# A change to a kernel

A Trainium2 kernel in raw Bass. Each change is traced through the code before it is run; then its result is given, and at the end why.

## The inputs

From the reference program:

~~~python
kernel_name = 'mk_conv_preact_d4_conv_nchw384_d9e6d1'
~~~

The reference program's inputs, by name, type and shape:

~~~text
x: float32 [8, 384, 32, 32]
L0_conv_w_qkv: float32 [1152, 384]
L0_conv_w_proj: float32 [384, 384]
L0_conv_b_proj: float32 [384]
L1_conv_ln1_g: float32 [384]
L1_conv_ln1_b: float32 [384]
L1_conv_Lambda: float32 [192, 2]
L1_conv_Bmat: float32 [192, 384, 2]
L1_conv_Cmat: float32 [384, 192, 2]
L1_conv_D: float32 [384]
L1_conv_log_step: float32 [192]
L1_conv_ln2_g: float32 [384]
L1_conv_ln2_b: float32 [384]
L1_conv_W_enc: float32 [768, 384]
L1_conv_W_dec: float32 [384, 384]
L2_conv_w77: float32 [384, 1, 7, 7]
L2_conv_b77: float32 [384]
L2_conv_w53: float32 [384, 1, 5, 3]
L2_conv_b53: float32 [384]
L2_conv_w35: float32 [384, 1, 3, 5]
L2_conv_b35: float32 [384]
L2_conv_w7w: float32 [384, 1, 1, 7]
L2_conv_w7h: float32 [384, 1, 7, 1]
L2_conv_w5w: float32 [384, 1, 1, 5]
L2_conv_w5h: float32 [384, 1, 5, 1]
L3_conv_Wk: float32 [384, 384]
L3_conv_Wv: float32 [384, 384]
L3_conv_Wr: float32 [384, 384]
L3_conv_Wo: float32 [384, 384]
L3_conv_ln_g: float32 [384]
L3_conv_ln_b: float32 [384]
L3_conv_w_param: float32 [384]
L3_conv_u: float32 [384]
L3_conv_conv_w: float32 [384, 384, 3, 3]
L3_conv_bn_g: float32 [384]
L3_conv_bn_b: float32 [384]
L3_conv_gamma_g: float32 [1, 384, 1, 1]
L3_conv_gamma_s: float32 [1, 384, 1, 1]
~~~

## The kernel

This version passes the check below. Parts that the changes do not touch are left out, as marked.

~~~python
from contextlib import ExitStack
import numpy as np
import concourse.bass as bass
from concourse import mybir
F32 = mybir.dt.float32
F32R = mybir.dt.float32r
ALU = mybir.AluOpType
ACT = mybir.ActivationFunctionType
AX = mybir.AxisListType
P = 128
HALF = 512
BANKS = 8
GROUPS = 32
GN_EPS = 1e-5
class Signal:
    def __init__(self, sem, per=None, head=0):
        self.sem, self.per, self.head, self.count = sem, per, head, 0
    def next(self):
        self.count += 1
        return self.sem
    def lead(self):
        self.count += self.head
        return self.sem, self.head
    def at(self, nth, i=None):
        assert self.per is None or nth <= self.per
        if i is None:
            return nth
        assert nth + self.head >= 1
        return i * self.per + nth + self.head
    def now(self, i=None):
        return self.count if i is None else i * self.per + self.count
    def start_pass(self):
        self.count = self.head
    def end_of_pass(self):
        assert self.per is None or self.count == self.head + self.per, (self.sem, self.count, self.head, self.per)
def as_f32(ap):
    return ap.bitcast(F32)
# ... lines 38 to 65 left out
        self.rstd = sb(name + "_rstd", [P, 1], F32)
        self.shift = sb(name + "_shift", [P, 1], F32)
# ... lines 68 to 100 left out
HEAD = 48
HEADS = 8
B, C, T = 8, 384, 1024
CT = C // P
def attention_layer(nc, const, x_in, x_out, w_qkv, w_proj, b_proj):
# ... lines 106 to 108 left out
    N = HEADS * UNITS
    RING, SLOTS, LAG = 4, 4, 2
# ... lines 111 to 114 left out
        first, last = h * HEAD, (h + 1) * HEAD
        edges = [first] + [e for e in (P, 2 * P) if first < e < last] + [last]
        PARTS.append([(a // P, a % P, a - first, b - a) for a, b in zip(edges, edges[1:])])
    PARTS_BY = [sum(len(parts) for parts in PARTS[:h]) for h in range(HEADS + 1)]
    ALL_PARTS = 16 * PARTS_BY[HEADS]
    LAST_HEAD = [max(h for h in range(HEADS) if any(part[0] == t for part in PARTS[h])) for t in range(CT)]
    PIECES = 4 * CT
    LATE = 2
    EARLY = PIECES - LATE
    PIECE_AT = {}
    for n in range(PIECES):
        head, part = ((0, n) if n < LATE else (3 + (n - LATE) // 2, (n - LATE) % 2))
# ... lines 127 to 134 left out
    NORMALISE_AT = [(1, 7), (1, 9), (1, 11)]
    HIGH_AT = [(1, 12), (1, 15), (2, 4)]
    LOW_AT = [(1, 13), (2, 2), (2, 7)]
    with ExitStack() as ctx:
# ... lines 139 to 145 stand in the diff
        gn = GroupNorm(nc, sb, const["turn"], "gn0")
        xin = sb("xin", [P, CT * T])
        xn_hi = sb("xn_hi", [P, CT, T], F32R)
        xn_lo = sb("xn_lo", [P, CT, T], F32R)
# ... lines 150 to 172 left out
        x_loaded, res_loaded, stored = (ctx.enter_context(nc.semaphore(n)) for n in ("x_loaded", "res_loaded", "stored"))
# ... lines 174 to 179 left out
        act_step = signal("act_step", 1, 1)
        gn_moments, gn_groups, gn_var, gn_rstd = (signal(n, 1, 1) for n in ("gn_moments", "gn_groups", "gn_var", "gn_rstd"))
# ... lines 182 to 207 left out
        TURNS = [(t, name) for t in range(CT) for name in ("k", "q", "v")] + [(t, "proj") for t in range(CT)]
# ... lines 209 to 232 left out
        def _(sp):
# ... lines 234 to 244 left out
            def stage(p, ahead, i):
                m, name, half = p // 4, ("k", "q")[p // 2 % 2], p % 2
                sp.wait_ge(qk_low.sem, qk_low.at(piece(p, ahead, i), i))
                for part, tile in (("hi", stage_hi), ("lo", stage_lo)):
                    target = staged_rows((name, part), ahead, i, m * P, (m + 1) * P)[:, cols_of(half)]
# ... lines 250 to 352 left out
        def _(act):
# ... lines 354 to 374 left out
            for n, (part, name) in enumerate(TURNS):
                act.wait_ge(turned.sem, turned.at(n + 1))
                target = proj_w[:, part, :] if name == "proj" else weights[name][0][:, part, :]
# ... lines 378 to 410 left out
        def _(dve):
# ... lines 412 to 452 left out
            def add_low(h, half, i):
                at = 64 * (h % 2)
                target = heads[at:at + HEAD, h // 2 % 2, cols_of(half)]
# ... lines 456 to 462 left out
            def divide(t, i):
                parts = 16 * PARTS_BY[LAST_HEAD[t] + 1]
# ... lines 465 to 477 left out
            for n, (t, name) in enumerate(TURNS[:SPLITS]):
                high, low = weights[name]
# ... lines 480 to 546 left out
        def _(pe):
            pe.sem_inc(*weighed.lead())
            def turn(n):
                part, name = TURNS[n]
# ... lines 551 to 732 left out
        cols = x[:, :, half * HALF:(half + 1) * HALF]
        return self.nc.vector.tensor_tensor(cols, cols, self.over_tiles(self.mean_psum[:, half, :]), ALU.subtract)
    def scalar_square(self, squares, x, half):
        cols = slice(half * HALF, (half + 1) * HALF)
# ... lines 737 to 742 left out
        cols = x[:, :, half * HALF:(half + 1) * HALF]
        return self.nc.vector.tensor_tensor(cols, cols, self.over_tiles(self.inv[:, half, :]), ALU.mult)
def s5_layer(nc, const, x_in, x_out, moments_out, w):
# ... lines 746 to 748 left out
    LN_EPS = 1e-5
# ... lines 750 to 752 left out
    RING = 4
    with ExitStack() as ctx:
        def sb(name, shape, dt=F32):
            return ctx.enter_context(nc.sbuf_tensor(name, shape, dt))
        def signal(name, per=None, head=0):
            return Signal(ctx.enter_context(nc.semaphore(name)), per, head)
# ... lines 759 to 766 left out
        gn = GroupNorm(nc, sb, const["turn"], "gn1")
        xin = sb("xin1", [P, CT * T])
        residuals = [sb(f"xres1_{n}", [P, CT, T]) for n in range(2)]
        xres = residuals[0]
# ... lines 771 to 781 left out
        gate = sb("gate1", [P, 2, HALF])
        x_sums = sb("x_sums", [P, 2, CT])
        out_sums = sb("out_sums", [P, 2, 2])
        psum = ctx.enter_context(nc.psum_tensor("psum1", [P, RING, HALF], F32))
# ... lines 786 to 788 left out
        x_loaded, res_added, stored = (ctx.enter_context(nc.semaphore(n)) for n in ("x_loaded1", "res_added1", "stored1"))
# ... lines 790 to 800 left out
        count, times, high, low, whole = u[:, 0, :].bitcast(mybir.dt.int32), u[:, 1, :], u[:, 2, :], u[:, 3, :], z[:, 0, :]
# ... lines 802 to 809 left out
        with nc.cleanup_on_exit(), ExitStack() as setup:
            lam_loaded, b_loaded, c_loaded, w_loaded, params = (nc.alloc_semaphore(n) for n in (
                "lam_loaded", "b_loaded", "c_loaded", "w_loaded", "params"))
            counted, v, s, mixed, bar, turned, kept, enc_split = (Signal(nc.alloc_semaphore(n)) for n in (
# ... lines 814 to 954 left out
        act_step = signal("act_step1")
        gn_moments, gn_groups, gn_var, gn_rstd, gn_shift = (signal(n + "1", 1) for n in (
            "gn_moments", "gn_groups", "gn_var", "gn_rstd", "gn_shift"))
# ... lines 958 to 982 left out
        out_made = signal("out_made", 2 * CT)
# ... lines 984 to 1048 left out
        def _(act):
            def group_norm(i):
# ... lines 1051 to 1055 left out
                for t in range(CT):
                    nc.scalar.activation(f1[i % 2][:, t, :], xin[:, t * T:(t + 1) * T], ACT.Identity,
                                         scale=gn.rstd[:, :], bias=gn.shift[:, :]).then_inc(normed.next(), 1)
# ... lines 1059 to 1071 left out
            def affine(at, g, b, scaled, made, i):
                for half in range(2):
                    act.wait_ge(scaled.sem, scaled.at(half + 1, i))
                    for t in range(CT):
                        nc.scalar.activation(at[:, t, cols(half)], at[:, t, cols(half)], ACT.Identity,
                                             scale=g[:, t:t + 1], bias=b[:, t:t + 1]).then_inc(made.next(), 1)
            def highs(i, half):
# ... lines 1079 to 1081 left out
                for t in range(CT):
                    nc.scalar.activation(y_hi[:, t, cols(half)], y[:, t, cols(half)], ACT.Identity,
                                         scale=rows["ln2_g"][:, t:t + 1], bias=rows["ln2_b"][:, t:t + 1]).then_inc(high_made.next(), 1)
            def wholes(i, half):
# ... lines 1086 to 1088 left out
                for t in range(CT):
                    nc.scalar.activation(residuals[i % 2][:, t, cols(half)], y[:, t, cols(half)], ACT.Identity,
                                         scale=rows["ln2_g"][:, t:t + 1], bias=rows["ln2_b"][:, t:t + 1]).then_inc(f_made.next(), 1)
            def input_sums(i):
                act.wait_ge(x_loaded, 16 * (i + 1))
                for n in range(2 * CT):
                    t, kind = n // 2, n % 2
# ... lines 1096 to 1173 left out
        def _(dve):
# ... lines 1175 to 1206 left out
            def scale(norm, at, inv_made, scaled, i):
# ... lines 1208 to 1289 left out
            def outputs(i, first, end):
                xres = residuals[i % 2]
# ... lines 1292 to 1485 left out
class LastWeights:
    CAP = 40.0
    LINEAR = ("Wk", "Wv", "Wr", "Wo")
    VECTORS = ("ln_g", "ln_b", "w_param", "u", "bn_g", "bn_b", "gamma_g", "gamma_s")
    def __init__(self, nc, ctx, w):
        def sb(name, shape):
# ... lines 1492 to 1498 stand in the diff
        self.conv_w = whole[:, linear:].rearrange("p (t a b c) -> p t a b c", t=CT, a=3, b=4)
        self.cols = {n: sb(n + "_3", [P, CT]) for n in self.VECTORS}
        self.decay, self.fade, self.cap, self.bn_scale, self.bn_minus = (
            sb(n, [P, CT]) for n in ("decay3", "fade3", "cap3", "bn_scale", "bn_minus"))
        self.top = sb("top3", [P, 1])
    def pieces(self, lin_rows, conv_rows):
        for n, name in enumerate(self.LINEAR):
# ... lines 1506 to 1512 left out
        V, cols = self.nc.vector, self.cols
# ... lines 1514 to 1517 left out
def depthwise_layer(nc, const, x_in, x_out, both, w, last):
    S = 32
# ... lines 1520 to 1524 left out
    QUADS = P // S
    WINDOW = GROUP * TAPS * ROW
    READ = WINDOW - (ROW - S)
    N = B * S
    RING = 4
    with nc.cleanup_on_exit(), ExitStack() as ctx:
        def sb(name, shape, dt=F32):
# ... lines 1532 to 1537 stand in the diff
        padded_dram = nc.dram_tensor("padded_dram", [CT * CHANNELS + LEAD], F32).ap()
        bias = sb("bias2", [P, CT])
        xt = sb("xt", [P, 2, S, B, S])
        late = last.store[:, :]
        tile, bands_end = S * N, S * N + GROUPS_T * WINDOW
        yt = [sb("dw_yt", [P, S, B, S]), late[:, 0:tile].rearrange("p (c b h) -> p c b h", c=S, b=B)]
        bands = late[:, tile:bands_end].rearrange("p (g c a r) -> p g c a r", g=GROUPS_T, c=GROUP, a=TAPS)
        xin_first = sb("dw_in", [P, RING - 2, T])
        xin = [xin_first[:, n, :] for n in range(RING - 2)] + [late[:, bands_end + n * T:bands_end + (n + 1) * T] for n in range(2)]
        rows_first, rows_second = (xt[:, n, :, :, :].rearrange("p c b h -> p (c b h)") for n in (1, 0))
        linear, block_rows = 4 * CT * C, 9 * C
# ... lines 1549 to 1551 left out
        psum = ctx.enter_context(nc.psum_tensor("psum2", [P, BANKS, 2, N], F32))
# ... lines 1553 to 1565 left out
        res_loaded = [nc.alloc_semaphore(f"dw_res_loaded{n}") for n in range(RING)]
        stored = [nc.alloc_semaphore(f"dw_stored{n}") for n in range(RING)]
# ... lines 1568 to 1605 left out
        def _(pool):
# ... lines 1607 to 1617 left out
            def load_bands(n):
# ... lines 1619 to 1623 left out
                for q in range(QUADS):
                    target = bands[q * S:(q + 1) * S, g, :, :, :].rearrange("p a b c -> p (a b c)")[:, 0:READ]
# ... lines 1626 to 1653 left out
        def _(act):
            conv_source = last.w["conv_w"].rearrange("(p m) c a b -> p m (c a b)", m=CT)
            def normalise(s):
# ... lines 1657 to 1660 left out
                nc.scalar.activation(xn[:, s % 2, :], xin[s % RING], ACT.Identity,
                                     scale=rstd[:, b:b + 1], bias=shift[:, b:b + 1]).then_inc(normed.next(), 1)
# ... lines 1663 to 1704 left out
        def _(dve):
# ... lines 1706 to 1744 left out
            for down, across, size in (("w7h", "w7w", 7), ("w5h", "w5w", 5)):
                product = crossed[:, :, 0:size, 0:size]
# ... lines 1747 to 1768 left out
        def _(pe):
# ... lines 1770 to 1791 left out
            for n, (blocks, _) in enumerate(weight_pieces):
# ... lines 1793 to 1798 left out
                for j, source in enumerate(blocks):
                    bank = psum[:, n % 4, :, :].rearrange("p c n -> p (c n)")
                    ins = nc.tensor.transpose(bank[:, j * P:(j + 1) * P], source, const["ident"])
                ins.then_inc(weight_turned.next(), 1)
def rwkv_layer(nc, const, x_in, x_out, last):
    S, LN_EPS, NEG = 32, 1e-5, -1e38
    SLOTS, BANK = 3, 6
    with ExitStack() as ctx:
        def sb(name, shape, dt=F32):
            return ctx.enter_context(nc.sbuf_tensor(name, shape, dt))
        def signal(name, per=None, head=0):
            return Signal(ctx.enter_context(nc.semaphore(name)), per, head)
        lin_w, conv_w, cols = last.lin_w, last.conv_w, last.cols
        decay, fade, top, cap, bn_scale, bn_minus = last.decay, last.fade, last.top, last.cap, last.bn_scale, last.bn_minus
        eps = sb("eps3", [P, 1])
# ... lines 1814 to 1825 stand in the diff
        to_e = sb("to_e", [P, SLOTS, T])
        num = sb("num3", [P, T + 2])
        den = sb("den3", [P, T + 2])
        gates = [(to_e[:, 0, 0:HALF]), (to_e[:, 0, HALF:T]), (to_f[:, 0, 1:1 + HALF]), (to_f[:, 0, 1 + HALF:1 + T]),
                 (to_a[:, 0, 0:HALF]), (to_a[:, 0, HALF:T])]
        psum = ctx.enter_context(nc.psum_tensor("psum3", [P, BANK, HALF], F32))
        norm_psum = ctx.enter_context(nc.psum_tensor("norm3", [P, 2, HALF], F32))
        norm = ChannelNorm(nc, to_a[:, 1, :].rearrange("p (a b) -> p a b", a=2), norm_psum, norm_psum, const["col_mean"], eps[:, :])
        ITEMS = 2 * CT
        def run(kind, first, last):
            return [(kind, n) for n in range(first, last)]
        RING = run("kv", 0, 6) + run("conv", 0, 1) + run("kv", 6, 10) + run("conv", 1, 2) + run("kv", 10, 12) + run("conv", 2, 7) + \
            run("gate", 0, 2 * CT) + run("conv", 7, 4 * CT)
        FACTOR = (1, 2, 0, 3)
        SCALAR_READS = [item for item in RING if item[0] != "conv" or item[1] % 4 == 0]
# ... lines 1841 to 1853 stand in the diff
        conv_read = signal("conv_read", len(VECTOR_READS))
        max_made = signal("max_made", ITEMS)
        gap_made = signal("gap_made", ITEMS)
        bent = signal("bent", 3 * ITEMS)
        a_exped = signal("a_exped", ITEMS)
        f_exped = signal("f_exped", ITEMS)
        e_exped = signal("e_exped", ITEMS)
# ... lines 1861 to 1863 left out
        den_made = signal("den_made", ITEMS)
        num_out = signal("num_out", ITEMS)
        den_out = signal("den_out", ITEMS)
        den_inv = signal("den_inv", ITEMS)
# ... lines 1868 to 1874 stand in the diff
        hn_made = signal("hn_made", 2 * CT)
        mixed = signal("mixed", 2 * CT)
        out_made = signal("out_made3", 2 * CT, 2 * CT)
        def half_of(ap, half):
            return ap[:, :, half * HALF:(half + 1) * HALF] if len(ap.shape) == 3 else ap[:, half * HALF:(half + 1) * HALF]
        def way(ap, backwards):
            return ap[:, ::-1] if backwards else ap
        def now(ap):
# ... lines 1883 to 1891 stand in the diff
            return RING.index((kind, n)) + 1
        def scalar_read_at(kind, n):
            return SCALAR_READS.index((kind, n)) + 1
        def side_columns(odd):
            return side[:, :].rearrange("p (a b) -> p a b", a=2)[:, :, odd::2]
# ... lines 1897 to 1913 stand in the diff
            for tile, value in ((num[:, :], 0.0), (den[:, :], 0.0), (to_f[:, 0, :], NEG), (to_f[:, 1, :], NEG), (to_f[:, 2, :], NEG)):
# ... lines 1915 to 1920 stand in the diff
            act.wait_ge(eps_made.sem, 1)
            def group_rstd(i):
                act.wait_ge(gn_var.sem, gn_var.at(1, i))
                gn.scalar_rstd(act, act_step, i, gn_rstd)
            def normalise(i):
                act.wait_ge(gn_shift.sem, gn_shift.at(1, i))
                if i is not None:
                    act.wait_ge(product.sem, product.at(filled_at("gate", 2 * CT - 1), i))
                for t in range(CT):
# ... lines 1930 to 1956 stand in the diff
                    act.wait_ge(gap_made.sem, gap_made.at(n + 1, i))
                    nc.scalar.activation(f, e, ACT.Relu, bias=fade[:, t:t + 1]).then_inc(bent.next(), 1)
                    if n > 1:
                        act.wait_ge(num_made.sem, num_made.at(n - 1, i))
                    nc.scalar.activation(a, e, ACT.Relu, scale=-1.0, bias=decay[:, t:t + 1]).then_inc(bent.next(), 1)
                    act.wait_ge(bent.sem, bent.at(3 * n + 1, i))
                    nc.scalar.activation(f, f, ACT.Exp, scale=-1.0).then_inc(f_exped.next(), 1)
                    act.wait_ge(bent.sem, bent.at(3 * n + 2, i))
                    nc.scalar.activation(a, a, ACT.Exp, scale=-1.0).then_inc(a_exped.next(), 1)
                    nc.scalar.activation(e, e, ACT.Relu, scale=-1.0, bias=cap[:, t:t + 1]).then_inc(bent.next(), 1)
                    act.wait_ge(bent.sem, bent.at(3 * n + 3, i))
                    nc.scalar.activation(e, e, ACT.Exp, scale=-1.0, bias=top[:, :]).then_inc(e_exped.next(), 1)
                def sigmoid(n):
                    if n < 4:
                        act.wait_ge(h_made.sem, h_made.at(4, i))
# ... lines 1972 to 1974 left out
                    act.wait_ge(product.sem, product.at(at, i))
                    nc.scalar.activation(gates[n], psum[:, (at - 1) % BANK, :], ACT.Sigmoid).then_inc(emptied.next(), 1)
                def inverse(n):
                    at = to_e[:, n % SLOTS, :]
                    act.wait_ge(den_out.sem, den_out.at(n + 1, i))
                    nc.scalar.activation(at, at, ACT.Ln).then_inc(act_step.next(), 1)
                    act.wait_ge(act_step.sem, act_step.now(i))
                    nc.scalar.activation(at, at, ACT.Exp, scale=-1.0).then_inc(den_inv.next(), 1)
# ... lines 1983 to 1985 left out
                for n in range(ITEMS):
# ... lines 1987 to 1990 left out
                    if n == 0:
                        keep_conv(0)
                        keep_kv(6, 4)
                    if n == 1:
                        keep_kv(10, 2)
# ... lines 1996 to 2001 stand in the diff
                            sigmoid(gate)
# ... lines 2003 to 2034 stand in the diff
            def variance(i):
                dve.wait_ge(gn_groups.sem, gn_groups.at(1, i))
                gn.vector_variance(dve, norm_psum[:, 0, 0:2], step, i, gn_var)
            def shift(i):
                dve.wait_ge(gn_rstd.sem, gn_rstd.at(1, i))
                gn.vector_shift(dve, step, i)
                dve.sem_inc(gn_shift.next(), 1)
            def mix(n, i):
                one, other, op = ((0, 2, ALU.subtract), (1, 2, ALU.add), (2, 1, ALU.subtract), (3, 1, ALU.subtract))[FACTOR[n]]
                dve.wait_ge(xp_made.sem, xp_made.at(1, i))
# ... lines 2045 to 2050 stand in the diff
            dve.wait_ge(prepared.sem, prepared.at(2))
# ... lines 2052 to 2059 stand in the diff
                    if backwards == 0:
                        dve.wait_ge(emptied.sem, emptied.at(scalar_read_at("kv", 4 * t + 1), i))
                    nc.vector.tensor_tensor_scan(
                        way(now(to_f[:, n % SLOTS, :]), backwards), decay[:, t:t + 1].broadcast_to([P, T]), way(k[:, t, :], backwards),
                        NEG, ALU.add, ALU.max).then_inc(max_made.next(), 1)
                def gap(n):
                    t, backwards = n // 2, n % 2
                    dve.wait_ge(max_made.sem, max_made.at(n + 1, i))
                    nc.vector.tensor_tensor(to_e[:, n % SLOTS, :], k[:, t, :], before(to_f[:, n % SLOTS, :], backwards),
                                            ALU.subtract).then_inc(gap_made.next(), 1)
                def den_scan(n):
                    backwards = n % 2
                    a, f = to_a[:, n % 2, :], now(to_f[:, n % SLOTS, :])
                    dve.wait_ge(f_exped.sem, f_exped.at(n + 1, i))
                    dve.wait_ge(a_exped.sem, a_exped.at(n + 1, i))
# ... lines 2075 to 2082 left out
                        dve.wait_ge(emptied.sem, emptied.at(scalar_read_at("kv", 4 * t + 3), i))
# ... lines 2084 to 2112 left out
                def both_ways(n):
                    at, ev = h[:, n // 2, :], now(to_f[:, n % SLOTS, :])
                    dve.wait_ge(step.sem, step.now(i))
                    dve.wait_ge(h_made.sem, h_made.at(n, i))
                    nc.vector.tensor_tensor(at, at, ev, ALU.add).then_inc(h_made.next(), 1)
                def sum_side(m, n):
                    at = filled_at("conv", 4 * m + n)
                    source = psum[:, (at - 1) % BANK, :].rearrange("p (a b) -> p a b", a=2)
                    if n == 1:
                        dve.wait_ge(emptied.sem, emptied.at(scalar_read_at("conv", 4 * m), i))
                    dve.wait_ge(product.sem, product.at(at, i))
                    if n != 3:
                        if n == 2:
                            dve.wait_ge(side_summed.sem, side_summed.at(4 * m + 2, i))
                        ins = nc.vector.scalar_tensor_tensor(side_columns(0), source, bn_scale[:, m:m + 1], side_columns(0), ALU.mult, ALU.add)
                        ins.then_inc(side_summed.next(), 1)
                    if n != 2:
                        if n == 3:
                            dve.wait_ge(side_summed.sem, side_summed.at(4 * m + 3, i))
                        scale = bn_minus if n == 1 else bn_scale
                        ins = nc.vector.scalar_tensor_tensor(side_columns(1), source, scale[:, m:m + 1], side_columns(1), ALU.mult, ALU.add)
# ... lines 2134 to 2147 stand in the diff
                    dve.wait_ge(summed.sem, summed.now(i))
                    nc.vector.tensor_tensor(at, at, half_of(tile[:, 2, :], half), ALU.add).then_inc(summed.next(), 1)
                maximum(0)
                gap(0)
                for n in range(ITEMS):
# ... lines 2153 to 2155 left out
                    if n + 1 < ITEMS:
                        gap(n + 1)
                    weigh_values(n)
                    if n > 0:
                        quotient(n - 1)
                    num_scan(n)
# ... lines 2162 to 2168 stand in the diff
                    if n == 1:
                        moments(i)
                    if n == 2:
                        variance(i)
                        for part in range(1, 4):
                            sum_side(0, part)
# ... lines 2175 to 2180 left out
                dve.wait_ge(h_made.sem, h_made.at(ITEMS, i))
                for half in range(2):
                    for t in range(CT):
                        n = 2 * t + half
                        at = half_of(h[:, t, :], half)
                        dve.wait_ge(emptied.sem, emptied.at(scalar_read_at("gate", n), i))
                        nc.vector.scalar_tensor_tensor(at, gates[n], 0.5, at, ALU.mult, ALU.mult).then_inc(h_made.next(), 1)
                    dve.wait_ge(h_made.sem, h_made.at(ITEMS + CT * (half + 1), i))
                    add_tiles(h, half, half_of(h[:, 0, :], half), h_summed)
                sum_side(1, 3)
                mix(0, i)
# ... lines 2192 to 2221 stand in the diff
            pe.sem_inc(*product.lead())
            def groups(i):
                pe.wait_ge(gn_moments.sem, gn_moments.at(1, i))
                gn.tensor_groups(pe, norm_psum[:, 0, 0:2], const["group_mean"]).then_inc(gn_groups.next(), 1)
            groups(None)
            with pe.Fori(0, B) as i:
                def fill(at):
                    kind, n = RING[at]
                    if at < BANK:
                        pe.wait_ge(out_made.sem, out_made.at(at + 1 - BANK, i))
                    elif RING[at - BANK] in SCALAR_READS:
                        pe.wait_ge(emptied.sem, emptied.at(SCALAR_READS.index(RING[at - BANK]) + 1, i))
                    else:
                        pe.wait_ge(conv_read.sem, conv_read.at(VECTOR_READS.index(RING[at - BANK]) + 1, i))
                    bank = psum[:, at % BANK, :]
                    if kind == "conv":
# ... lines 2238 to 2240 left out
                        if m == 0:
                            pe.wait_ge(mixes_made.sem, mixes_made.at(n % 4 + 1 - 4, i))
                        for down in range(3):
                            for t in range(CT):
                                ins = nc.tensor.matmul(bank, conv_w[:, t, down, factor, m * P:(m + 1) * P],
                                                       mixes[:, factor, t, down:down + S, :].rearrange("p a b -> p (a b)"),
# ... lines 2247 to 2258 stand in the diff
                    if RING[at] == ("conv", 10):
                        pe.wait_ge(gn_var.sem, gn_var.at(1, i))
                        for half in range(2):
                            pe.wait_ge(h_summed.sem, h_summed.at(2 * half + 2, i))
                            norm.tensor_mean(norm_psum, v[:, 0, :], half).then_inc(averaged.next(), 1)
                    if RING[at] == ("conv", 11):
                        for half in range(2):
                            pe.wait_ge(sq_summed.sem, sq_summed.at(2 * half + 2, i))
                            norm.tensor_mean(norm_psum, v[:, 0, :], half).then_inc(varied.next(), 1)
# ... lines 2268 to 2273 stand in the diff
                    if item in SCALAR_READS:
                        pe.wait_ge(emptied.sem, emptied.at(SCALAR_READS.index(item) + 1, i))
                    else:
                        pe.wait_ge(conv_read.sem, conv_read.at(VECTOR_READS.index(item) + 1, i))
                    for t in range(CT):
                        ins = nc.tensor.matmul(psum[:, (MIX + n) % BANK, :], lin_w["Wo"][:, t, m * P:(m + 1) * P],
                                               half_of(h[:, t, :], half), start=(t == 0), stop=(t == CT - 1))
                    ins.then_inc(mixed.next(), 1)
            for s in (gn_groups, product, averaged, varied, mixed):
                s.end_of_pass()
def build(nc, args, x_out):
    with ExitStack() as ctx:
# ... lines 2286 to 2291 stand in the diff
        y = x_out.rearrange("b c h w -> b c (h w)")
        x1 = nc.dram_tensor("x1", [B, C, T], F32).ap()
        x2 = nc.dram_tensor("x2", [B, C, T], F32).ap()
        x3 = nc.dram_tensor("x3", [B, C, T], F32).ap()
        attention_layer(nc, const, x, x1, args["L0_conv_w_qkv"], args["L0_conv_w_proj"], args["L0_conv_b_proj"])
        moments = ctx.enter_context(nc.sbuf_tensor("x2_moments", [P, B, 2], F32))
        s5_layer(nc, const, x1, x2, moments, {k[8:]: v for k, v in args.items() if k.startswith("L1_conv_")})
        last = LastWeights(nc, ctx, {k[8:]: v for k, v in args.items() if k.startswith("L3_conv_")})
# ... lines 2300 to 2315 left out
~~~

## The check

Each version is built for the chip and then run in the instruction-level simulator with its race detector on. The run must end, and the outputs must be finite and agree with the reference within bounds. A version can fail by a data race, a semaphore race, a deadlock, NaN or inf, wrong values, a read of memory that it has not written, or a refusal by the build. The simulator fills memory that was never written with NaN and refuses most reads of bytes that still belong to an earlier tile.

## Change 1, to the kernel above

~~~diff
--- before.py
+++ after.py
@@ -139,7 +139,8 @@
         def sb(name, shape, dt=F32):
             return ctx.enter_context(nc.sbuf_tensor(name, shape, dt))
         def signal(name, per=None, head=0):
-            return Signal(ctx.enter_context(nc.semaphore(name)), per, head)
+            const["spent"].append(nc.alloc_semaphore(name))
+            return Signal(const["spent"][-1], per, head)
         weights = {name: [sb(f"{name}_w_{part}", [P, CT, C], F32R) for part in ("hi", "lo")] for name in ("q", "k", "v")}
         proj_w = sb("proj_w", [P, CT, C])
         proj_b = sb("proj_b", [P, CT])
@@ -1492,7 +1493,9 @@
             return ctx.enter_context(nc.sbuf_tensor(name, shape, F32))
         self.nc, self.w = nc, w
         linear, conv = len(self.LINEAR) * CT * C, CT * 3 * 4 * C
+        self.store_at = (nc.sbuf_base + 31) // 32 * 32
         self.store = sb("last_weights", [P, linear + conv])
+        assert nc.sbuf_base == self.store_at + 4 * (linear + conv)
         whole = self.store[:, :]
         self.lin_w = {name: whole[:, n * CT * C:(n + 1) * CT * C].rearrange("p (t c) -> p t c", t=CT)
                       for n, name in enumerate(self.LINEAR)}
@@ -1532,6 +1535,7 @@
             return ctx.enter_context(nc.sbuf_tensor(name, shape, dt))
         def signal(name):
             return Signal(nc.alloc_semaphore(name))
+        ctx.callback(nc.clear_and_free_semaphores, const["spent"])
         moments = sb("moments2", [P, B, 2])
         var, rstd, shift = (sb(n + "2", [P, B]) for n in ("var", "rstd", "shift"))
         CHANNELS = P * TAPS * ROW
@@ -1814,12 +1818,27 @@
         eps_made, prepared = (Signal(ctx.enter_context(nc.semaphore(n))) for n in ("eps_made3", "prepared3"))
         gn = GroupNorm(nc, sb, const["turn"], "gn3")
         xin = sb("xin3", [P, CT * T])
-        xres = sb("xres3", [P, CT, T])
+        xp_hi = sb("xp_hi", [P, CT, T], F32R)
+        xp_at = (nc.sbuf_base + 31) // 32 * 32
         xp = sb("xp", [P, CT, S + 2, S + 2])
+        assert nc.sbuf_base == xp_at + 4 * CT * (S + 2) * (S + 2)
+        xp_lo = nc.alloc_sbuf_tensor_at("xp_lo", [P, CT, S + 2, S + 2], F32R, offset=xp_at)
+        k_at = (nc.sbuf_base + 31) // 32 * 32
         k = sb("k3", [P, CT, T])
+        assert nc.sbuf_base == k_at + 4 * CT * T
         v = sb("v3", [P, CT, T])
         h = k
+        mixes_at = (nc.sbuf_base + 31) // 32 * 32
         mixes = sb("mixes", [P, 4, CT, S + 2, S // 2])
+        assert nc.sbuf_base == mixes_at + 4 * 4 * CT * (S + 2) * S // 2
+        linear_at = [last.store_at + 4 * CT * C * n for n in range(4)]
+        slots = [nc.alloc_sbuf_tensor_at(f"lin_slot{n}", [P, CT, C], F32R, offset=linear_at[n]) for n in range(4)]
+        parts_kv = nc.alloc_sbuf_tensor_at("lin_parts_kv", [P, 4, CT, C], F32R, offset=mixes_at)
+        parts_r = nc.alloc_sbuf_tensor_at("lin_parts_r", [P, 2, CT, C], F32R, offset=k_at)
+        parts = {("Wk", n): parts_kv[:, n, :, :] for n in range(2)} | {("Wv", n): parts_kv[:, 2 + n, :, :] for n in range(2)} | \
+            {("Wr", n): parts_r[:, n, :, :] for n in range(2)}
+        parts_dram = {key: nc.dram_tensor(f"{key[0]}_part{key[1]}", [P, CT, C], F32).ap() for key in parts}
+        wo_dram = nc.dram_tensor("Wo_turned", [P, CT, C], F32).ap()
         side = sb("side3", [P, T])
         to_a = sb("to_a", [P, 2, T])
         to_f = sb("to_f", [P, SLOTS, T + 2])
@@ -1841,13 +1860,17 @@
         VECTOR_READS = [item for item in RING if item not in SCALAR_READS]
         MIX = len(RING)
         assert (MIX + 2 * CT) % BANK == 0
-        x_loaded, res_loaded, stored = (ctx.enter_context(nc.semaphore(n)) for n in ("x_loaded3", "res_loaded3", "stored3"))
+        x_loaded, res_copied, side_stored, out_stored = (ctx.enter_context(nc.semaphore(n)) for n in (
+            "x_loaded3", "res_copied3", "side_stored3", "out_stored3"))
+        parts_stored, k_parts_loaded, v_high_loaded, v_low_loaded, r_parts_loaded, wo_loaded = (ctx.enter_context(nc.semaphore(n)) for n in (
+            "parts_stored", "k_parts_loaded", "v_high_loaded", "v_low_loaded", "r_parts_loaded", "wo_loaded"))
+        part_high, part_low = (Signal(ctx.enter_context(nc.semaphore(n))) for n in ("part_high", "part_low"))
         xin_free = signal("xin_free3")
         framed = signal("framed")
         step = signal("step3", 10 + CT, 10)
         act_step = signal("act_step3", 1 + 2 + ITEMS, 1)
-        gn_moments, gn_groups, gn_var, gn_rstd, gn_shift, xp_made = (signal(n + "3", 1, 1) for n in (
-            "gn_moments", "gn_groups", "gn_var", "gn_rstd", "gn_shift", "xp_made"))
+        gn_moments, gn_groups, gn_var, gn_rstd, gn_shift, xp_made, xp_high, xp_low = (signal(n + "3", 1, 1) for n in (
+            "gn_moments", "gn_groups", "gn_var", "gn_rstd", "gn_shift", "xp_made", "xp_high", "xp_low"))
         mixes_made = signal("mixes_made", 4, 4)
         product = signal("product3", len(RING), len(RING))
         emptied = signal("emptied3", len(SCALAR_READS))
@@ -1868,7 +1891,8 @@
         h_made = signal("h_made", ITEMS + 2 * CT)
         side_summed = signal("side_summed", 4 * CT)
         side_bent = signal("side_bent", CT)
-        side_used = signal("side_used", CT)
+        side_scaled = signal("side_scaled", CT)
+        side_free, out_free = signal("side_free", CT, 1), signal("out_free", CT, CT)
         averaged, centred, squared, varied, inv_made, scaled = (signal(n + "3", 2) for n in (
             "averaged", "centred", "squared", "varied", "inv_made", "scaled"))
         h_summed, sq_summed = (signal(n, 4) for n in ("h_summed", "sq_summed"))
@@ -1883,9 +1907,9 @@
             return ap[:, 1:T + 1]
         def before(ap, backwards):
             return ap[:, 2:T + 2] if backwards else ap[:, 0:T]
-        def rows_of(t, half):
+        def rows_of(tile, t, half):
             top = 1 + half * S // 2
-            return xp[:, t, top:top + S // 2, 1:1 + S]
+            return tile[:, t, top:top + S // 2, 1:1 + S]
         def columns(n):
             return xp[:, :, :, n:n + S - 1:2]
         def filled_at(kind, n):
@@ -1897,17 +1921,38 @@
         block = ctx.enter_context(nc.Block())
         @block.sync
         def _(sp):
-            sp.sem_inc(stored, 16)
             sp.dma_start(xin[:, :], x_in[0:1].rearrange("a (p t) n -> p (a t n)", t=CT)).then_inc(x_loaded, 16)
+            sp.dma_start(wo_dram, last.lin_w["Wo"]).then_inc(parts_stored, 16)
+            for n, name in enumerate(("Wk", "Wv", "Wr")):
+                sp.wait_ge(part_low.sem, part_low.at(n + 1))
+                for part in range(2):
+                    sp.dma_start(parts_dram[name, part], as_f32(parts[name, part])).then_inc(parts_stored, 16)
+            sp.wait_ge(parts_stored, 16 * 7)
+            def load_k():
+                for part in range(2):
+                    sp.dma_start(as_f32(slots[part][:, :, :]), parts_dram["Wk", part]).then_inc(k_parts_loaded, 16)
+            def load_v_low():
+                sp.dma_start(as_f32(slots[3][:, :, :]), parts_dram["Wv", 1]).then_inc(v_low_loaded, 16)
+            load_k()
+            sp.dma_start(as_f32(slots[2][:, :, :]), parts_dram["Wv", 0]).then_inc(v_high_loaded, 16)
+            load_v_low()
             with sp.Fori(0, B) as i:
+                sp.dma_start(x_out[bass.ds(i, 1)].rearrange("a (p t) n -> p (a t n)", t=CT),
+                             x_in[bass.ds(i, 1)].rearrange("a (p t) n -> p (a t n)", t=CT)).then_inc(res_copied, 16)
                 sp.wait_ge(xin_free.sem, i + 1)
                 sp.dma_start(xin[:, :], x_in[bass.ds((i + 1) % B, 1)].rearrange("a (p t) n -> p (a t n)", t=CT)).then_inc(x_loaded, 16)
-                sp.wait_ge(stored, i * 16 + 16)
-                sp.dma_start(xres[:, :, :].rearrange("p t n -> p (t n)"), x_in[bass.ds(i, 1)].rearrange("a (p t) n -> p (a t n)", t=CT)).then_inc(res_loaded, 16)
-                sp.wait_ge(out_made.sem, out_made.at(2 * CT, i))
-                sp.dma_start(x_out[bass.ds(i, 1)].rearrange("a (p t) n -> p (a t n)", t=CT), xres[:, :, :].rearrange("p t n -> p (t n)")).then_inc(stored, 16)
-            sp.wait_ge(stored, 16 * B + 16)
+                sp.wait_ge(product.sem, product.at(filled_at("kv", 4 * CT - 1), i))
+                for part in range(2):
+                    sp.dma_start(as_f32(slots[part][:, :, :]), parts_dram["Wr", part]).then_inc(r_parts_loaded, 16)
+                sp.dma_start(last.lin_w["Wo"], wo_dram).then_inc(wo_loaded, 16)
+                sp.wait_ge(product.sem, product.at(filled_at("gate", 2 * CT - 1), i))
+                load_k()
+                sp.wait_ge(mixed.sem, mixed.at(2 * CT, i))
+                load_v_low()
             sp.wait_ge(x_loaded, 16 * B + 16)
+            sp.wait_ge(res_copied, 16 * B)
+            sp.wait_ge(k_parts_loaded, 32 * B + 32)
+            sp.wait_ge(v_low_loaded, 16 * B + 16)
         @block.gpsimd
         def _(pool):
             pool.memset(xp[:, :, :, :], 0.0).then_inc(framed.next(), 1)
@@ -1915,6 +1960,22 @@
                 pool.memset(tile[:, 0:1], value).then_inc(framed.next(), 1)
                 pool.memset(tile[:, T + 1:T + 2], value).then_inc(framed.next(), 1)
             pool.memset(eps[:, :], LN_EPS).then_inc(eps_made.next(), 1)
+            pool.sem_inc(*side_free.lead())
+            pool.sem_inc(*out_free.lead())
+            for i in range(B):
+                pool.wait_ge(res_copied, 16 * (i + 1))
+                for m in range(CT):
+                    target = x_out[i:i + 1].rearrange("a (p t) n -> t p (a n)", t=CT)[m]
+                    pool.wait_ge(side_scaled.sem, side_scaled.at(m + 1, i))
+                    pool.dma_start(target, side[:, :], accum_op=ALU.add).then_inc(side_stored, 16)
+                    pool.wait_ge(side_stored, 16 * (CT * i + m + 1))
+                    pool.sem_inc(side_free.sem, 1)
+                for m in range(CT):
+                    target = x_out[i:i + 1].rearrange("a (p t) n -> t p (a n)", t=CT)[m]
+                    pool.wait_ge(out_made.sem, out_made.at(2 * m + 2, i))
+                    pool.dma_start(target, v[:, m, :], accum_op=ALU.add).then_inc(out_stored, 16)
+                    pool.wait_ge(out_stored, 16 * (CT * i + m + 1))
+                    pool.sem_inc(out_free.sem, 1)
         @block.scalar
         def _(act):
             act.wait_ge(framed.sem, framed.at(11))
@@ -1930,27 +1991,39 @@
                     ins = nc.scalar.activation(xp[:, t, 1:S + 1, 1:S + 1], xin[:, t * T:(t + 1) * T].rearrange("p (a b) -> p a b", b=S),
                                                ACT.Identity, scale=gn.rstd[:, :], bias=gn.shift[:, :])
                 ins.then_inc(xp_made.next(), 1)
-                act.wait_ge(xp_made.sem, xp_made.at(1, i))
+            def keep_high(i):
+                for t in range(CT):
+                    ins = nc.scalar.activation(xp_hi[:, t, :], xin[:, t * T:(t + 1) * T], ACT.Identity, scale=gn.rstd[:, :], bias=gn.shift[:, :])
+                ins.then_inc(xp_high.next(), 1)
+                act.wait_ge(xp_high.sem, xp_high.at(1, i))
                 act.sem_inc(xin_free.sem, 1)
             nc.scalar.preload_act_table_set("natural_log_exp_and_others")
+            for name in ("Wk", "Wv", "Wr"):
+                nc.scalar.copy(parts[name, 0], last.lin_w[name]).then_inc(part_high.next(), 1)
             group_rstd(None)
             normalise(None)
+            keep_high(None)
+            act.sem_inc(*out_made.lead())
             with act.Fori(0, B) as i:
                 def keep_kv(first, count):
                     for n in range(first, first + count):
                         t = n // 4
                         act.wait_ge(product.sem, product.at(filled_at("kv", n), i))
+                        if n % 4 == 2:
+                            act.wait_ge(out_free.sem, out_free.at(t + 1 - CT, i))
                         target = half_of((k if n % 4 < 2 else v)[:, t, :], n % 2)
                         nc.scalar.copy(target, psum[:, (filled_at("kv", n) - 1) % BANK, :]).then_inc(emptied.next(), 1)
                 def keep_conv(m):
                     at = filled_at("conv", 4 * m)
-                    if m > 0:
-                        act.wait_ge(side_used.sem, side_used.at(m, i))
+                    act.wait_ge(side_free.sem, side_free.at(m, i))
                     act.wait_ge(product.sem, product.at(at, i))
                     source = psum[:, (at - 1) % BANK, :].rearrange("p (a b) -> p a b", a=2)
                     nc.scalar.activation(side_columns(0), source, ACT.Identity, scale=bn_scale[:, m:m + 1], bias=cols["bn_b"][:, m:m + 1])
                     nc.scalar.activation(side_columns(1), source, ACT.Identity,
                                          scale=bn_scale[:, m:m + 1], bias=cols["bn_b"][:, m:m + 1]).then_inc(emptied.next(), 1)
+                def scale_side(m):
+                    act.wait_ge(side_bent.sem, side_bent.at(m + 1, i))
+                    nc.scalar.activation(side[:, :], side[:, :], ACT.Copy, scale=cols["gamma_s"][:, m:m + 1]).then_inc(side_scaled.next(), 1)
                 def exps(n):
                     t = n // 2
                     a, f, e = to_a[:, n % 2, :], now(to_f[:, n % SLOTS, :]), to_e[:, n % SLOTS, :]
@@ -1996,6 +2069,7 @@
                     if n == 2:
                         group_rstd(i)
                     if n == 3:
+                        scale_side(0)
                         keep_conv(1)
                     if n == 4:
                         for gate in range(2 * CT):
@@ -2003,32 +2077,43 @@
                         nc.scalar.preload_act_table_set("natural_log_exp_and_others")
                 normalise(i)
                 inverse(ITEMS - 1)
+                keep_high(i)
                 for half in range(2):
                     act.wait_ge(centred.sem, centred.at(half + 1, i))
                     norm.scalar_square(v, h, half).then_inc(squared.next(), 1)
-                keep_conv(2)
+                scale_side(1)
                 for half in range(2):
                     act.wait_ge(varied.sem, varied.at(half + 1, i))
                     norm.scalar_log(half).then_inc(act_step.next(), 1)
                 act.wait_ge(act_step.sem, act_step.now(i))
                 for half in range(2):
                     norm.scalar_exp(half).then_inc(inv_made.next(), 1)
+                keep_conv(2)
                 for half in range(2):
                     act.wait_ge(scaled.sem, scaled.at(half + 1, i))
                     for t in range(CT):
                         at = half_of(h[:, t, :], half)
                         nc.scalar.activation(at, at, ACT.Identity, scale=cols["ln_g"][:, t:t + 1],
                                              bias=cols["ln_b"][:, t:t + 1]).then_inc(hn_made.next(), 1)
-            for s in (act_step, gn_rstd, xp_made, emptied, bent, a_exped, f_exped, e_exped, den_inv, squared, inv_made, hn_made):
+                scale_side(2)
+                for n in range(2 * CT):
+                    m, half = n // 2, n % 2
+                    act.wait_ge(mixed.sem, mixed.at(n + 1, i))
+                    nc.scalar.activation(half_of(v[:, m, :], half), psum[:, (MIX + n) % BANK, :], ACT.Copy,
+                                         scale=cols["gamma_g"][:, m:m + 1]).then_inc(out_made.next(), 1)
+            for s in (act_step, gn_rstd, xp_made, xp_high, emptied, bent, a_exped, f_exped, e_exped, den_inv, squared, inv_made, hn_made,
+                      side_scaled, out_made):
                 s.end_of_pass()
         @block.vector
         def _(dve):
+            for n, name in enumerate(("Wk", "Wv", "Wr")):
+                dve.wait_ge(part_high.sem, part_high.at(n + 1))
+                nc.vector.tensor_tensor(parts[name, 1], last.lin_w[name], as_f32(parts[name, 0]), ALU.subtract).then_inc(part_low.next(), 1)
             g0, g1, g2, minus = conv_w[:, :, :, 0, :], conv_w[:, :, :, 1, :], conv_w[:, :, :, 3, :], conv_w[:, :, :, 2, :]
             nc.vector.tensor_tensor(minus, g0, g2, ALU.add).then_inc(prepared.next(), 1)
             dve.wait_ge(prepared.sem, prepared.at(1))
             nc.vector.tensor_tensor(minus, minus, g1, ALU.subtract).then_inc(prepared.next(), 1)
             dve.wait_ge(framed.sem, framed.at(11))
-            dve.sem_inc(*out_made.lead())
             def moments(i):
                 dve.wait_ge(x_loaded, 16 if i is None else i * 16 + 32)
                 gn.vector_moments(dve, xin[:, :], step, i, gn_moments)
@@ -2045,6 +2130,14 @@
                 if i is not None:
                     dve.wait_ge(product.sem, product.at(filled_at("conv", 4 * (CT - 1) + n), i))
                 nc.vector.tensor_tensor(mixes[:, FACTOR[n]], columns(one), columns(other), op).then_inc(mixes_made.next(), 1)
+            def keep_low(i):
+                dve.wait_ge(xp_high.sem, xp_high.at(1, i))
+                dve.wait_ge(mixes_made.sem, mixes_made.at(4, i))
+                for t in range(CT):
+                    inner = (slice(1, S + 1), slice(1, S + 1))
+                    ins = nc.vector.tensor_tensor(xp_lo[:, t, inner[0], inner[1]], xp[:, t, inner[0], inner[1]],
+                                                  as_f32(xp_hi[:, t, :]).rearrange("p (a b) -> p a b", b=S), ALU.subtract)
+                ins.then_inc(xp_low.next(), 1)
             moments(None)
             variance(None)
             shift(None)
@@ -2052,8 +2145,10 @@
             nc.vector.scalar_tensor_tensor(g1, minus, 0.5, g1, ALU.mult, ALU.add).then_inc(prepared.next(), 1)
             dve.wait_ge(prepared.sem, prepared.at(3))
             nc.vector.tensor_scalar(minus, minus, 0.5, None, ALU.mult).then_inc(prepared.next(), 1)
+            dve.wait_ge(parts_stored, 16 * 7)
             for n in range(4):
                 mix(n, None)
+            keep_low(None)
             with dve.Fori(0, B) as i:
                 def maximum(n):
                     t, backwards = n // 2, n % 2
@@ -2134,14 +2229,9 @@
                         ins.then_inc(side_summed.next(), 1)
                     dve.wait_ge(side_summed.sem, side_summed.now(i))
                     dve.sem_inc(conv_read.next(), 1)
-                def add_side(m):
-                    if m == 0:
-                        dve.wait_ge(res_loaded, i * 16 + 16)
-                    at = xres[:, m, :]
+                def bend(m):
                     dve.wait_ge(side_summed.sem, side_summed.at(4 * m + 4, i))
                     nc.vector.scalar_tensor_tensor(side[:, :], side[:, :], 0.01, side[:, :], ALU.mult, ALU.max).then_inc(side_bent.next(), 1)
-                    dve.wait_ge(side_bent.sem, side_bent.at(m + 1, i))
-                    nc.vector.scalar_tensor_tensor(at, side[:, :], cols["gamma_s"][:, m:m + 1], at, ALU.mult, ALU.add).then_inc(side_used.next(), 1)
                 def add_tiles(tile, half, first, summed):
                     at = half_of(v[:, 0, :], half)
                     nc.vector.tensor_tensor(at, first, half_of(tile[:, 1, :], half), ALU.add).then_inc(summed.next(), 1)
@@ -2162,7 +2252,7 @@
                     if n > 0 and n % 2 == 0:
                         both_ways(n - 1)
                     if n == 3:
-                        add_side(0)
+                        bend(0)
                     if n == 4:
                         sum_side(1, 1)
                     current(n)
@@ -2192,30 +2282,23 @@
                 for half in range(2):
                     dve.wait_ge(averaged.sem, averaged.at(half + 1, i))
                     norm.vector_centre(h, half).then_inc(centred.next(), 1)
-                add_side(1)
+                bend(1)
                 for half in range(2):
                     dve.wait_ge(squared.sem, squared.at(half + 1, i))
                     add_tiles(v, half, half_of(v[:, 0, :], half), sq_summed)
                 mix(1, i)
-                sum_side(2, 1)
                 for half in range(2):
                     dve.wait_ge(inv_made.sem, inv_made.at(half + 1, i))
                     norm.vector_scale(h, half).then_inc(scaled.next(), 1)
+                sum_side(2, 1)
                 sum_side(2, 2)
                 mix(2, i)
                 sum_side(2, 3)
+                bend(2)
                 mix(3, i)
-                add_side(2)
-                for n in range(2 * CT):
-                    m, half = n // 2, n % 2
-                    dve.wait_ge(mixed.sem, mixed.at(n + 1, i))
-                    at = half_of(xres[:, m, :], half)
-                    if half == 0:
-                        dve.wait_ge(side_used.sem, side_used.at(m + 1, i))
-                    nc.vector.scalar_tensor_tensor(at, psum[:, (MIX + n) % BANK, :], cols["gamma_g"][:, m:m + 1],
-                                                                      at, ALU.mult, ALU.add).then_inc(out_made.next(), 1)
+                keep_low(i)
             for s in (step, gn_moments, gn_var, gn_shift, max_made, gap_made, kv_made, num_made, den_made, ev_made, num_out, den_out,
-                      h_made, h_summed, sq_summed, side_bent, side_used, side_summed, conv_read, mixes_made, centred, scaled, out_made):
+                      h_made, h_summed, sq_summed, side_summed, side_bent, conv_read, mixes_made, centred, scaled, xp_low):
                 s.end_of_pass()
         @block.tensor
         def _(pe):
@@ -2247,12 +2330,23 @@
                                                        start=(down == 0 and t == 0), stop=(down == 2 and t == CT - 1))
                     else:
                         m, half = (n // 4 if kind == "kv" else n // 2), n % 2
-                        weights = lin_w["Wr" if kind == "gate" else "Wk" if n % 4 < 2 else "Wv"]
-                        for t in range(CT):
-                            ins = nc.tensor.matmul(bank.rearrange("p (a b) -> p a b", b=S), weights[:, t, m * P:(m + 1) * P],
-                                                   rows_of(t, half), start=(t == 0), stop=(t == CT - 1))
+                        if (kind, n) == ("kv", 0):
+                            pe.wait_ge(k_parts_loaded, i * 32 + 32)
+                        if (kind, n) == ("kv", 2):
+                            pe.wait_ge(v_high_loaded, 16)
+                            pe.wait_ge(v_low_loaded, i * 16 + 16)
+                        if (kind, n) == ("gate", 0):
+                            pe.wait_ge(r_parts_loaded, i * 32 + 32)
+                        high, low = slots[2:4] if kind == "kv" and n % 4 >= 2 else slots[0:2]
+                        for x_low in range(2):
+                            for t in range(CT):
+                                for w in (high,) if x_low else (high, low):
+                                    moving = rows_of(xp_lo, t, half) if x_low else xp_hi[:, t, half * HALF:(half + 1) * HALF].rearrange(
+                                        "p (a b) -> p a b", b=S)
+                                    ins = nc.tensor.matmul(bank.rearrange("p (a b) -> p a b", b=S), w[:, t, m * P:(m + 1) * P], moving,
+                                                           start=(t == 0 and x_low == 0 and w is high), stop=(t == CT - 1 and x_low == 1))
                     ins.then_inc(product.next(), 1)
-                pe.wait_ge(xp_made.sem, xp_made.at(0, i))
+                pe.wait_ge(xp_low.sem, xp_low.at(0, i))
                 for at in range(len(RING)):
                     if RING[at] == ("conv", 3):
                         groups(i)
@@ -2268,6 +2362,8 @@
                     fill(at)
                 for n in range(2 * CT):
                     m, half = n // 2, n % 2
+                    if n == 0:
+                        pe.wait_ge(wo_loaded, i * 16 + 16)
                     if n < 2:
                         pe.wait_ge(hn_made.sem, hn_made.at(CT * (n + 1), i))
                     item = RING[MIX + n - BANK]
@@ -2286,6 +2382,7 @@
         tiles = {name: ctx.enter_context(nc.sbuf_tensor(name, shape, F32)) for name, shape in
                  (("ident", [P, P]), ("group_mean", [P, P]), ("col_mean", [P, P]))}
         const = {name: tile[:, :] for name, tile in tiles.items()}
+        const["spent"] = []
         const["turn"] = ctx.enter_context(nc.semaphore("turn"))
         make_constants(nc, const["ident"], const["group_mean"], const["col_mean"])
         x = args["x"].rearrange("b c h w -> b c (h w)")
~~~

### Trace

1. Hunks in order.
   - Attention `signal`: its semaphores become allocated ones, collected in `const["spent"]`.
   - `LastWeights`: records `store_at` and asserts it.
   - `depthwise_layer`: registers `ctx.callback(nc.clear_and_free_semaphores, const["spent"])`.
   - rwkv tiles: `xres` goes and `xp_hi` comes. `xp_lo` lies on `xp`, `slots` on the four linear weights, `parts_kv` on `mixes`, `parts_r` on `k`; seven DRAM tensors are added.
   - Semaphores: new DMA counters, `xp_high`, `xp_low`, `side_scaled`, `side_free`, `out_free`.
   - SP: weight parts go out and come back; the residual is copied DRAM to DRAM.
   - Pool: accumulating stores of `side` and `v`.
   - ACT: `keep_high`, `scale_side`, final scaling into `v`; `keep_conv(2)` moves.
   - DVE: low parts, `keep_low`, `bend`; `sum_side(2, 1)` moves; the final adds go.
   - PE: three F32R products replace one fp32 product; new load waits.
   - `build`: creates `const["spent"]`.

2. Sizes. `xres` was 3·1024·4 = 12288 B and `xp_hi` is the same, so there is no growth. `parts_kv` is 4·3·384·4 = 18432 B inside `mixes` at 4·4·3·34·16 = 26112 B. `parts_r` is 9216 B inside `k` at 12288 B. A slot is 4608 B at `store_at + 4 * CT * C * n`, exactly one linear weight, so `conv_w` behind them is untouched. The asserts check the computed offsets.

3. Start-up: can an alias be overwritten while its old contents are needed? ACT copies Wk, Wv, Wr to high parts. DVE subtracts after `part_high`. SP stores after `part_low`. With the Wo store there are 1 + 6 = 7 DMAs, and `sp.wait_ge(parts_stored, 16 * 7)` is the full count. Only then do loads overwrite slots 0 to 3. Slot 2 (Wr) was last read by the subtraction, which `part_low.at(3)` covers; slot 3 (Wo) was read by the counted store. `mixes` is first written after `dve.wait_ge(parts_stored, 16 * 7)`. `k` is first written by `keep_kv`, behind a product that needed `k_parts_loaded`, issued after the SP wait.

4. Weight rotation. Trip 0: kv 0 waits `k_parts_loaded` at 32 (initial pair), kv 2 waits 16 on both V semaphores. SP waits product of kv 11, then loads Wr into slots 0 and 1 and Wo into slot 3; all K and V matmuls are finished then. Gate 0 waits 32, the first `mixed` matmul waits `wo_loaded` 16. K reloads after gate 5 and V low after all six `mixed`. Trip 1 needs 64 and 32: reached. Final waits 32·8 + 32 and 16·8 + 16 equal what is issued. Each shared semaphore is waited on at its full total, with no later pair issued before that.

5. `xp`, `xp_hi` and `xp_lo`. `keep_low` waits `xp_high.at(1, i)` = i + 2 and `mixes_made.at(4, i)` = 4i + 8, so all mixes have read `xp` before its interior is overwritten. Would the border be lost? `keep_low` writes only 1 to S in both dims, `normalise` likewise, so the memset zeros remain. PE waits `xp_low.at(0, i)` = i + 1; `keep_low(None)` supplies 1. Overwriting for the next pass comes after `normalise` waits for gate 5, the last reader of both moving tiles; `keep_high` follows on the same queue. Conv reads `mixes` only.

6. `xin_free` moved into `keep_high`, after `xp_high`. The `normalise` reads of `xin` stand earlier on ACT, whose queue the Trainium skill's PSUM page calls strict FIFO, and the wait covers the last instruction. `gn.rstd` and `gn.shift` now live longer; the next rewrite is ACT's own `group_rstd` in the next trip, and DVE's `shift` waits for that.

7. The `side` chain. `keep_conv(m)` waits `side_free.at(m, i)` = 3i + m + 1. The lead gives 1 and each finished store one more, so m = 1 in trip 0 needs 2: store 0 finished. Could this form a cycle? The store needs `side_scaled`, from `scale_side(0)`, which stands just before `keep_conv(1)` and needs `bend(0)` at DVE n = 3. The removed `add_side(0)` stood at the same place and `keep_conv(1)` already waited for it, so no new backward edge appears. The same holds for `bend(1)` and `scale_side(1)`.

8. Moved `keep_conv(2)` and `sum_side(2, 1)`. RING has 30 entries, conv 8 at 26, conv 11 at 29. PE reaches conv 11 needing bank 29 − 6 = 23, gate 4, already emptied. `varied`, `inv_made` and `scaled` therefore do not need conv 8 read. ACT's `keep_conv(2)` precedes the `hn_made` work, and `mixed` n = 2 reuses conv 8's bank after `emptied`. `sum_side(2, 1..3)` free the banks for n = 3 to 5. DVE waits on `emptied` only after `vector_scale` has issued. No cycle.

9. Output through `v`. `out_made` leads by 6 on ACT and gains 6 per trip; PE's bank waits 6i + at + 1 fit banks (30 + n) % 6 = n. ACT writes `v` after `mixed`, hence after the squares and their means were read. `keep_kv` waits `out_free.at(t + 1 - CT, i)` = 3i + t + 1: for trip 1, t = 0 that is 4, meaning lead 3 plus store 0. Other scratch writes of `v` follow `keep_kv`.

10. DRAM accumulation. The Trainium skill's DMA page says an accumulate loses a write landing in between and that accumulation belongs to GpSimd. Pool waits `res_copied` before the first, and each store's semaphore before the next. Does copy i + 1 fill copy i's count? SP issues it after `mixed` of trip i, which depends on `keep_conv(1)`, hence on a store made after `res_copied` reached 16(i + 1). Closed. The "(p t)" target rows match the loaded layout.

11. PE arithmetic: high·high, high·low weights, then low·high. `start` holds for t = 0 with the high weight only; `stop` for t = 2 of the low pass, which has one matmul. One group per bank. The dropped low·low term is tiny.

12. Legality. Slots are filled by DMA through `as_f32` and read as F32R; their values were rounded by ACT and DVE writes to F32R. Activation Copy with a `[P, 1]` scale is new in `rwkv_layer`; the Trainium skill gives scale as a pointer operand but says no more of Copy than that it has its own operand handling. No refusal follows from printed lines.

13. Deferred semaphores. The callback is registered on depthwise's inner stack, so it runs before the outer `cleanup_on_exit` ends. The Block's entry is in left-out lines, and the total semaphore count cannot be formed. Attention's waits are two layers earlier.

14. Counters: `side_scaled` 3, `side_bent` 3, `out_made` 6 + 6, `xp_high` and `xp_low` 1 + 1 meet `end_of_pass`. DVE no longer waits for `mixed`, but its next-trip `maximum(0)` waits for new `emptied` values.

15. No fault found. The riskiest new access is `xp_lo` over `xp`, closed by `dve.wait_ge(mixes_made.sem, mixes_made.at(4, i))` and the gate wait in `normalise`. What remains is a builder rule on F32R or Copy, or the deferred clear. The forecast is that the version passes.

Verdict before the run: it passes the check (chance of passing: 75 in 100).

### Result

The version passed the check. It also gave the right result on a Trainium2 chip.

## Why change 1 passed

A near version deadlocked:

~~~text
DeadlockException: Deadlock detected!
simulate(): machine quiescent with 17 timeline(s) still parked — deadlock:
  Core 0: DVE waits for SP, SP waits for PE, PE waits for DVE.
  The program has branches, so an instruction said to be still to come may never run.
  Core 0: DVE is stuck at I-16439 (BNStats, kernel.py:70): x_loaded3 (Se
~~~

From that version to this one (the hunks that bear on the fault; 12 others are left out):

~~~diff
--- before.py
+++ after.py
@@ -1939,4 +1940,6 @@
                 sp.dma_start(x_out[bass.ds(i, 1)].rearrange("a (p t) n -> p (a t n)", t=CT),
                              x_in[bass.ds(i, 1)].rearrange("a (p t) n -> p (a t n)", t=CT)).then_inc(res_copied, 16)
+                sp.wait_ge(xin_free.sem, i + 1)
+                sp.dma_start(xin[:, :], x_in[bass.ds((i + 1) % B, 1)].rearrange("a (p t) n -> p (a t n)", t=CT)).then_inc(x_loaded, 16)
                 sp.wait_ge(product.sem, product.at(filled_at("kv", 4 * CT - 1), i))
                 for part in range(2):
@@ -1945,6 +1948,4 @@
                 sp.wait_ge(product.sem, product.at(filled_at("gate", 2 * CT - 1), i))
                 load_k()
-                sp.wait_ge(xin_free.sem, i + 1)
-                sp.dma_start(xin[:, :], x_in[bass.ds((i + 1) % B, 1)].rearrange("a (p t) n -> p (a t n)", t=CT)).then_inc(x_loaded, 16)
                 sp.wait_ge(mixed.sem, mixed.at(2 * CT, i))
                 load_v_low()
~~~

The place that could most easily have broken is the place of the next `xin` load among the SP waits. In each trip DVE runs `moments(i)` after `n == 1` and waits for `x_loaded` at `i * 16 + 32`, so at 32 in trip 0. Only the load issued inside SP's own trip can supply that value. PE calls `groups(i)` ahead of ("conv", 3), entry 15 of RING, and waits there for `gn_moments`. Gate 5 is entry 24, so PE reaches it only after that load has landed.

The near version placed `sp.wait_ge(xin_free.sem, i + 1)` and the load behind `sp.wait_ge(product.sem, product.at(filled_at("gate", 2 * CT - 1), i))`. SP then waits for PE, PE for DVE, and DVE for SP. The message shows this ring and names DVE at BNStats on `x_loaded3`. It does not name the SP and PE waits, so gate 5 and `groups(i)` are the likely ones.

Here the load stands ahead of both `product` waits and needs only `xin_free`, which the `keep_high` of the pass before has raised. The rule comes from the code: SP runs in order, so a load must precede any SP wait that depends on its data.

The trace in hindsight. The forecast was right. Steps 3 to 5, 7 and 9 decided it, closing the aliases, weight reloads and output stores with printed waits. The main risk was only half closed: step 6 followed `xin_free` and the overwrite of `xin`, but no step tested where the `xin` load stands among SP's waits against `moments(i)` and `groups(i)`. That is the place where the near version deadlocked. Step 13 rested on left-out lines and step 12 partly on an unstated Copy rule. The passing check and the right chip result settle those doubts for this version: the build accepts the operands, and the deferred clear does no harm.

To carry over. When a change adds waits to an in-order DMA queue inside a loop, check for each load behind a new wait whether the awaited instruction itself depends, through other engines, on that load.
